# A change to a kernel

A Trainium2 kernel in raw Bass. Each change is traced through the code before it is run; then its result is given, and at the end why.

## The inputs

From the reference program:

~~~python
kernel_name = 'mk_flamingo_gated_d1_seqx_r4_97c036'
~~~

The reference program's inputs, by name, type and shape:

~~~text
x: float32 [2, 1024, 256]
ctx_1024: float32 [2, 77, 256]
mask_BxS2_bk0: bool [2, 77]
g_xattn: float32 [1]
g_ffn: float32 [1]
L0_xattn_Wq: float32 [256, 256]
L0_xattn_bq: float32 [256]
L0_xattn_Wk: float32 [512, 256]
L0_xattn_bk: float32 [512]
L0_xattn_Wfc: float32 [256, 256]
L0_xattn_bfc: float32 [256]
L0_ffn_k0: bool [512, 1024]
L0_ffn_k1: bool [1024, 1024]
L0_ffn_k2: bool [1024, 256]
L0_ffn_s0: float32 []
L0_ffn_s1: float32 []
L0_ffn_s2: float32 []
~~~

## The kernel

This version passes the check below. Parts that the changes do not touch are left out, as marked.

~~~python
from contextlib import ExitStack
import numpy as np
import concourse.bass as bass
from concourse import mybir
P = 128
B, S, D, L, H = 2, 1024, 256, 77, 1024
CHUNK = 512
NC = B * S // CHUNK
CB = S // CHUNK
T = CHUNK // P
KD = D // P
KH = H // P
BL = B * L
HB = 2 * KH
TB = 512 // D
HALVES = T // TB
HALF = CHUNK // HALVES
W1_BY_ACT = 3
WARM_UP = 9
NF = 4
N_SCALE = 2.0 ** 10
W0_SCALE = 2.0 ** -4
W1_SCALE = 2.0 ** -10
# ... lines 24 to 32 stand in the diff
    x_rows = x.rearrange("(c p t) d -> p c t d", c=NC, p=P)
    out_rows = out.rearrange("(c p t) d -> p c t d", c=NC, p=P)
    ctx = ExitStack()
    with ctx:
        def sb(name, shape, dt=f32):
            return ctx.enter_context(nc.sbuf_tensor(name, shape, dt))
# ... lines 39 to 45 stand in the diff
        wq_sb = sb("wq_sb", [P, KD, D])
        wfcT_sb = sb("wfcT_sb", [P, KD, D])
        cols = sb("cols", [P, 6])
        bfc_sb = sb("bfc_sb", [L, D])
        mask_sb = sb("mask_sb", [P, BL], u8)
        scal = sb("scal", [P, 5])
        k0_sb = sb("k0_sb", [P, 2 * KD, H], u8)
        k1_sb = sb("k1_sb", [P, KH, H], u8)
        k2_sb = sb("k2_sb", [P, KH, D], u8)
        W0 = sb("W0", [P, KD, H], f16)
        W0_top = sb("W0_top", [P, KD, H], f16)
        W0_bottom = sb("W0_bottom", [P, KD, H], f16)
        W1 = sb("W1", [P, KH, H], f16)
        W2 = sb("W2", [P, KH, D], f16)
        ident = sb("ident", [P, P])
        ones = sb("ones", [P, P])
        wq_mean = sb("wq_mean", [P, 2, KD])
        wqc = sb("wqc", [P, KD, D])
        bq_wide = sb("bq_wide", [P, KD, P])
        KT = sb("KT", [P, B, KD, L])
        VT = sb("VT", [P, B, KD, L])
        warm_up = sb("warm_up", [P, 512], f16)
        G = sb("G", [P, KD, NC, L])
        key_bias = sb("key_bias", [P, NC, L])
        V2 = sb("V2", [L, NC, D])
        gates = sb("gates", [P, 2])
        gate_x = sb("gate_x", [P, NC])
        all_masked = sb("all_masked", [P, 4, B])
# ... lines 74 to 93 stand in the diff
        h1 = [sb(f"h1_{h}", [P, KH, CHUNK], f16) for h in ("hi", "lo")]
        h2 = [sb(f"h2_{h}", [P, KH, CHUNK], f16) for h in ("hi", "lo")]
        hid = [ctx.enter_context(nc.psum_tensor(f"hid{i}", [P, 512], f32)) for i in range(NF)]
# ... lines 97 to 110 stand in the diff
        setup_step = sem("setup_step")
        wqc_done, bq_wide_done = sem("wqc_done"), sem("bq_wide_done")
        K_mm, G_mm, qb_mm, V_mm, V2_mm = sem("K_mm"), sem("G_mm"), sem("qb_mm"), sem("V_mm"), sem("V2_mm")
        key_bias_done = sem("key_bias_done")
        KT_done, VT_done, G_done, V2_done = sem("KT_done"), sem("VT_done"), sem("G_done"), sem("V2_done")
        gates_done, weight_scale_done = sem("gates_done"), sem("weight_scale_done")
# ... lines 117 to 132 stand in the diff
        def _(sp):
            sp.dma_start(wq_sb[:], wq).then_inc(wq_in, 16)
# ... lines 135 to 155 stand in the diff
            sp.wait_ge(stored, 16 * (NC - 1 + T))
# ... lines 157 to 162 stand in the diff
            nc.gpsimd.memset(ident[:], 0.0).then_inc(ident_step, 1)
            pool.wait_ge(ident_step, 1)
            nc.gpsimd.affine_select(out=ident[:], in_=ident[:], compare_op=ALU.not_equal, fill=1.0, base=0,
                                    pattern=[[-1, P]], channel_multiplier=1).then_inc(ident_step, 1)
            pool.wait_ge(weight_scale_done, 1)
            pool.wait_ge(k0_in, 16)
            for i, part in enumerate((W0_top, W0_bottom)):
                nc.gpsimd.tensor_scalar(part[:], k0_sb[:, i * KD:(i + 1) * KD], weight_scale[:, i:i + 1], 0.0,
                                        ALU.mult, ALU.add).then_inc(W0_parts_done, 1)
            pool.wait_ge(W0_parts_done, 2)
            nc.gpsimd.tensor_tensor(W0[:], W0_top[:], W0_bottom[:], ALU.add).then_inc(W0_done, 1)
            for k in range(W1_BY_ACT, KH):
                if k in (W1_BY_ACT, KH // 2):
                    pool.wait_ge(k1_in[k // (KH // 2)], 16)
                nc.gpsimd.tensor_scalar(W1[:, k], k1_sb[:, k], weight_scale[:, 2:3], weight_scale[:, 3:4],
                                        ALU.mult, ALU.add).then_inc(W1_done, 1)
            pool.wait_ge(k2_in, 16)
# ... lines 180 to 222 stand in the diff
                    nc.scalar.activation(KT[:, b, m], ps_K[:, m], ACT.Identity,
                                         bias=cols[:, m:m + 1]).then_inc(KT_done, 1)
            def evacuate_G(b):
                act.wait_ge(G_mm, b + 1)
                for c in range(b * CB, (b + 1) * CB):
                    nc.scalar.activation(G[:, :, c], ps_G, ACT.Copy).then_inc(G_done, 1)
            def evacuate_V(b):
                act.wait_ge(V_mm, b + 1)
                for m in range(KD):
                    nc.scalar.activation(VT[:, b, m], ps_V[:, m], ACT.Identity,
                                         bias=cols[:, KD + m:KD + m + 1]).then_inc(VT_done, 1)
            def scale_W1(k):
                nc.scalar.activation(W1[:, k], k1_sb[:, k], ACT.Identity, bias=weight_scale[:, 3:4],
                                     scale=weight_scale[:, 2:3]).then_inc(W1_by_act_done, 1)
            act.wait_ge(cols_in, 16)
# ... lines 238 to 359 stand in the diff
            V.scalar_tensor_tensor(signs[:, 1], scal[:, 2:4], 0.0, signs[:, 0],
                                   ALU.is_gt, ALU.subtract).then_inc(setup_step, 1)
            dve.wait_ge(setup_step, 2)
            V.tensor_scalar(weight_scale[:, 0:1], signs[:, 1, 0:1], 2 * W0_SCALE, None, ALU.mult)
            V.tensor_scalar(weight_scale[:, 1:2], signs[:, 1, 0:1], -2 * W0_SCALE, None, ALU.mult)
            V.tensor_scalar(weight_scale[:, 2:3], signs[:, 1, 1:2], 2 * W1_SCALE, None, ALU.mult)
            V.tensor_scalar(weight_scale[:, 3:4], signs[:, 1, 1:2], -W1_SCALE, None,
                            ALU.mult).then_inc(weight_scale_done, 1)
            dve.wait_ge(wq_in, 16)
            V.reduce_sum(wq_mean[:, 0], wq_sb[:], AX.X).then_inc(setup_step, 1)
            dve.wait_ge(setup_step, 3)
            V.tensor_scalar(wq_mean[:, 1], wq_mean[:, 0], -1.0 / D, None, ALU.mult).then_inc(setup_step, 1)
            dve.wait_ge(setup_step, 4)
            for k in range(KD):
                V.tensor_scalar(wqc[:, k], wq_sb[:, k], wq_mean[:, 1, k:k + 1], None,
                                ALU.add).then_inc(wqc_done, 1)
            dve.wait_ge(cols_in, 16)
            dve.wait_ge(ones_set, 1)
            for k in range(KD):
# ... lines 379 to 384 stand in the diff
                for c in range(b * CB, (b + 1) * CB):
                    V.scalar_tensor_tensor(key_bias[:, c], mask_sb[:, b * L:(b + 1) * L], MASKED, ps_qb,
                                           ALU.mult, ALU.add).then_inc(key_bias_done, 1)
            def evacuate_V2(b):
                dve.wait_ge(V2_mm, b + 1)
                for c in range(b * CB, (b + 1) * CB):
                    V.tensor_tensor(V2[:, c], ps_V2, bfc_sb[:], ALU.add).then_inc(V2_done, 1)
# ... lines 392 to 398 stand in the diff
            V.tensor_reduce(all_masked[:, 0], mask_sb[:].rearrange("p (b l) -> p b l", b=B), AX.X,
                            ALU.min).then_inc(setup_step, 1)
            dve.wait_ge(setup_step, 6)
            V.scalar_tensor_tensor(out_gate[:, 0:1], signs[:, 2, 0:1], OUT_SCALE, signs[:, 2, 1:2],
                                   ALU.mult, ALU.mult).then_inc(setup_step, 1)
            V.tensor_scalar(all_masked[:, 1], all_masked[:, 0], -1.0, 1.0, ALU.mult, ALU.add).then_inc(setup_step, 1)
            dve.wait_ge(setup_step, 8)
            V.tensor_tensor(out_gate[:, 1:2], out_gate[:, 0:1], scal[:, 4:5], ALU.mult).then_inc(setup_step, 1)
            V.reciprocal(all_masked[:, 2], all_masked[:, 1]).then_inc(setup_step, 1)
            dve.wait_ge(setup_step, 10)
            V.tensor_tensor(all_masked[:, 3], all_masked[:, 2], all_masked[:, 2], ALU.subtract).then_inc(setup_step, 1)
            dve.wait_ge(gates_done, 1)
            V.tensor_tensor(out_gate[:, 2:3], out_gate[:, 1:2], gates[:, 1:2], ALU.mult)
            dve.wait_ge(setup_step, 11)
            for c in range(NC):
                last = V.tensor_tensor(gate_x[:, c:c + 1], all_masked[:, 3, c // CB:c // CB + 1], gates[:, 0:1],
# ... lines 415 to 506 stand in the diff
                return last
            def project_K(b):
                for m in range(KD):
                    last = product(ps_K[:, m], lambda k: wkT_sb[:, k, m * P:(m + 1) * P],
                                   lambda k: ctxT_sb[:, k, b * L:(b + 1) * L])
                last.then_inc(K_mm, 1)
            def project_V(b):
                for m in range(KD):
                    last = product(ps_V[:, m], lambda k: wvT_sb[:, k, m * P:(m + 1) * P],
                                   lambda k: ctxT_sb[:, k, b * L:(b + 1) * L])
                last.then_inc(V_mm, 1)
            def fold_keys(b):
                pe.wait_ge(KT_done, KD * (b + 1))
                for m in range(KD):
                    last = product(ps_G[:, m], lambda k: wqc[:, k, m * P:(m + 1) * P], lambda k: KT[:, b, k])
                last.then_inc(G_mm, 1)
# ... lines 523 to 527 left out
            for _ in range(WARM_UP):
                nc.tensor.matmul(hid[3][:, :], warm_up[:, 0:P], warm_up[:], start=True, stop=True)
            pe.wait_ge(ctx_in, 16)
            pe.wait_ge(wk_in, 16)
            project_K(0)
            pe.wait_ge(wv_in, 16)
            project_V(0)
            pe.wait_ge(wqc_done, KD)
# ... lines 536 to 563 stand in the diff
    a = {name: np.asarray(v) for name, v in inputs.items()}
    def tiles(m):
        return np.ascontiguousarray(m.reshape(m.shape[0] // P, P, m.shape[1]).transpose(1, 0, 2))
# ... lines 567 to 573 stand in the diff
        "wq": tiles(a["L0_xattn_Wq"]),
        "wfcT": tiles(a["L0_xattn_Wfc"].T),
        "bias_cols": np.concatenate([a["L0_xattn_bk"].reshape(-1, P).T, a["L0_xattn_bq"].reshape(-1, P).T], 1),
        "bfc": a["L0_xattn_bfc"],
        "mask": a["mask_BxS2_bk0"].reshape(BL),
        "scalars": np.concatenate([a[n].reshape(1) for n in
                                   ("g_xattn", "g_ffn", "L0_ffn_s0", "L0_ffn_s1", "L0_ffn_s2")]),
        "k0": tiles(a["L0_ffn_k0"]),
        "k1": tiles(a["L0_ffn_k1"]),
        "k2": tiles(a["L0_ffn_k2"]),
# ... lines 584 to 588 left out
    out = nc.dram_tensor("out", (B * S, D), mybir.dt.float32, kind="ExternalOutput").ap()
    flamingo_kernel(nc, *args, out)
    r = run_bass_kernel_spmd(nc, [arrays], core_ids=[0])
    return r.results[0]["out"].reshape(B, S, D)
~~~

## The check

Each version is built for the chip and then run in the instruction-level simulator with its race detector on. The run must end, and the outputs must be finite and agree with the reference within bounds. A version can fail by a data race, a semaphore race, a deadlock, NaN or inf, wrong values, a read of memory that it has not written, or a refusal by the build. The simulator fills memory that was never written with NaN and refuses most reads of bytes that still belong to an earlier tile. The race detector takes semaphore waits and drains, with what follows from them, as order. Queue order serves between TensorE's matmuls and transposes, except in the row-tile case below; on another engine it does not order a compute instruction's write after an earlier compute instruction's read, whatever the distance. It also counts as data races, when nothing orders them, two engines on one PSUM bank and 32-partition quadrant, reads included; two matmuls from different row tiles of one tiling mode into one bank and quadrant; and two Pool instructions in which different Q7 cores both read or both write the same 16 partitions, the cores being counted from each operand's start partition. A wait on an engine's compute instruction covers its earlier compute instructions. Most reads of SBUF or PSUM bytes last written under another tensor's name are refused, padding included.

## Change 1, to the kernel above

~~~diff
--- before.py
+++ after.py
@@ -24,9 +24,11 @@
 OUT_SCALE = 4.0 / (N_SCALE * W0_SCALE * W1_SCALE)
 MASKED = -1e30
 EPS = 1e-5
+STAT_STEPS = 2
 RSTD_STEPS = 5
-X1_STEP = 2 + RSTD_STEPS + HALVES + 3
-ATTEND_STEPS = 2 * (2 + RSTD_STEPS) + HALVES + 3
+QUERY_STEPS = STAT_STEPS + RSTD_STEPS
+NORM_STEPS = 4 + STAT_STEPS + RSTD_STEPS
+X1_STEP = 4
 def flamingo_kernel(nc, x, xT, ctxT, wkT, wvT, wq, wfcT, bias_cols, bfc, mask, scalars, k0, k1, k2, out):
     f32, f16, u8, i32 = mybir.dt.float32, mybir.dt.float16, mybir.dt.uint8, mybir.dt.int32
     ALU, ACT, AX = mybir.AluOpType, mybir.ActivationFunctionType, mybir.AxisListType
@@ -39,7 +41,7 @@
         def sem(name):
             return ctx.enter_context(nc.semaphore(name))
         x_sb = sb("x_sb", [P, NC, T, D])
-        xT_sb = sb("xT_sb", [P, KD, CHUNK])
+        xT_sb = sb("xT_sb", [P, HALVES, KD, HALF])
         ctxT_sb = sb("ctxT_sb", [P, KD, BL])
         wkT_sb = sb("wkT_sb", [P, KD, D])
         wvT_sb = sb("wvT_sb", [P, KD, D])
@@ -74,20 +76,25 @@
         signs = sb("signs", [P, 3, 2])
         weight_scale = sb("weight_scale", [P, 5])
         out_gate = sb("out_gate", [P, 3])
-        stats = sb("stats", [P, T, 6])
-        mean_var = sb("mean_var", [P, T, 2])
-        var_eps = sb("var_eps", [P, T])
-        std = sb("std", [P, T])
-        rstd_guess = sb("rstd_guess", [P, T])
-        newton = sb("newton", [P, 2, T])
+        class Rows:
+            def __init__(self, name, n):
+                self.stats = sb(f"{name}_stats", [P, n, 6])
+                self.mean_var = sb(f"{name}_mean_var", [P, n, 2])
+                self.var_eps = sb(f"{name}_var_eps", [P, n])
+                self.std = sb(f"{name}_std", [P, n])
+                self.guess = sb(f"{name}_guess", [P, n])
+                self.newton = sb(f"{name}_newton", [P, 2, n])
+                self.rstd = sb(f"{name}_rstd", [P, n])
+                self.step = sem(f"{name}_step")
+                self.std_done = sem(f"{name}_std_done")
+        queries = Rows("queries", T)
+        norms = [Rows(f"norms{h}", TB) for h in range(HALVES)]
         wait_bearer = sb("wait_bearer", [P, 1])
-        rstd_q = sb("rstd_q", [P, T])
         scores = sb("scores", [P, T, L])
         neg_max = sb("neg_max", [P, T])
         probs = sb("probs", [P, T, L])
         prob_sum = sb("prob_sum", [P, T])
         row_scale = sb("row_scale", [P, 2, T])
-        rstd_n = sb("rstd_n", [P, T])
         probsT = sb("probsT", [L, CHUNK])
         xn = sb("xn", [P, T, D])
         nT = [sb(f"nT_{h}", [P, KD, CHUNK], f16) for h in ("hi", "lo")]
@@ -97,14 +104,15 @@
         aux = [ctx.enter_context(nc.psum_tensor(f"aux{i}", [P, 512], f32)) for i in range(4)]
         ps_K, ps_V, ps_G = (h[:, 0:L * KD].rearrange("p (a b) -> p a b", a=KD) for h in hid[0:3])
         ps_qb, ps_V2 = hid[3][:, 0:L], aux[2][0:L, 0:D]
-        ps_scores = aux[0][:, 0:T * L].rearrange("p (t l) -> p t l", t=T)
-        ps_probsT = [aux[1], aux[0]]
-        ps_nT = [aux[h][:, :].rearrange("p (k n) -> p k n", k=KD) for h in range(HALVES)]
-        ps_rows = [aux[2 + t // TB][:, (t % TB) * D:(t % TB + 1) * D] for t in range(T)]
+        ps_scores, ps_probsT, ps_rows, ps_nT = ([aux[i], aux[j]] for i, j in ((0, 3), (1, 3), (2, 3), (0, 1)))
+        ps_scores = [s[:, 0:TB * L].rearrange("p (t l) -> p t l", t=TB) for s in ps_scores]
+        ps_rows = [s[:, :].rearrange("p (t d) -> p t d", t=TB) for s in ps_rows]
+        ps_nT = [s[:, :].rearrange("p (k n) -> p k n", k=KD) for s in ps_nT]
         ctx_in, wk_in, wv_in, wq_in, wfc_in = sem("ctx_in"), sem("wk_in"), sem("wv_in"), sem("wq_in"), sem("wfc_in")
         cols_in, scal_in, mask_in, bfc_in = sem("cols_in"), sem("scal_in"), sem("mask_in"), sem("bfc_in")
         x_in = [sem(f"x_in{c}") for c in range(NC)]
-        xT_in = sem("xT_in")
+        x_in_second = sem("x_in_second")
+        xT_in = [sem(f"xT_in{h}") for h in range(HALVES)]
         k0_in, k1_in, k2_in = sem("k0_in"), [sem(f"k1_in{i}") for i in range(2)], sem("k2_in")
         ident_step = sem("ident_step")
         ones_set, warm_up_set = sem("ones_set"), sem("warm_up_set")
@@ -117,16 +125,24 @@
         W1_by_act_done = sem("W1_by_act_done")
         W0_parts_done, W0_done, W1_done, W2_done = (sem("W0_parts_done"), sem("W0_done"),
                                                      sem("W1_done"), sem("W2_done"))
-        attend_step = sem("attend_step")
-        std_done = sem("std_done")
-        scores_mm, neg_max_done, probs_done = sem("scores_mm"), sem("neg_max_done"), sem("probs_done")
-        probsT_mm, probsT_done, values_mm = sem("probsT_mm"), sem("probsT_done"), sem("values_mm")
-        xn_done, nT_mm, nT_hi_done, nT_lo_done = (sem("xn_done"), sem("nT_mm"), sem("nT_hi_done"),
-                                                  sem("nT_lo_done"))
+        def half_sems(name):
+            return [sem(f"{name}{h}") for h in range(HALVES)]
+        scores_mm, neg_max_done, probs_done = map(half_sems, ("scores_mm", "neg_max_done", "probs_done"))
+        probsT_mm, probsT_done, values_mm = map(half_sems, ("probsT_mm", "probsT_done", "values_mm"))
+        xn_done, nT_mm, nT_hi_done, nT_lo_done = map(half_sems, ("xn_done", "nT_mm", "nT_hi_done", "nT_lo_done"))
         hidden_mm, hi_done, lo_done = sem("hidden_mm"), sem("hi_done"), sem("lo_done")
         rows_mm, rows_done = sem("rows_mm"), sem("rows_done")
         stored = sem("stored")
         block = ctx.enter_context(nc.Block())
+        both = range(HALVES)
+        def tiles_of(h):
+            return range(h * TB, (h + 1) * TB)
+        def span(h):
+            return slice(h * TB, (h + 1) * TB)
+        def groups_before(c, part):
+            return HB * part if part is not None else HB * c + HB
+        def columns(part):
+            return slice(0, CHUNK) if part is None else slice(part * HALF, (part + 1) * HALF)
         def at(tensor, c):
             return tensor[:, c] if isinstance(c, int) else tensor[:, bass.ds(c, 1)]
         @block.sync
@@ -135,21 +151,31 @@
             sp.dma_start(ctxT_sb[:], ctxT).then_inc(ctx_in, 16)
             sp.dma_start(wkT_sb[:], wkT).then_inc(wk_in, 16)
             sp.dma_start(wvT_sb[:], wvT).then_inc(wv_in, 16)
-            sp.dma_start(x_sb[:, 0], x_rows[:, 0]).then_inc(x_in[0], 16)
-            sp.dma_start(xT_sb[:], xT[:, 0]).then_inc(xT_in, 16)
+            sp.dma_start(x_sb[:, 0, span(0)], x_rows[:, 0, span(0)]).then_inc(x_in[0], 16)
+            sp.dma_start(x_sb[:, 0, span(1)], x_rows[:, 0, span(1)]).then_inc(x_in_second, 16)
+            sp.dma_start(xT_sb[:, 0], xT[:, 0, 0]).then_inc(xT_in[0], 16)
             sp.dma_start(wfcT_sb[:], wfcT).then_inc(wfc_in, 16)
             sp.dma_start(k0_sb[:], k0).then_inc(k0_in, 16)
             for i in range(2):
                 part = slice(i * KH // 2, (i + 1) * KH // 2)
                 sp.dma_start(k1_sb[:, part], k1[:, part]).then_inc(k1_in[i], 16)
+            sp.dma_start(xT_sb[:, 1], xT[:, 0, 1]).then_inc(xT_in[1], 16)
             sp.dma_start(k2_sb[:], k2).then_inc(k2_in, 16)
             for c in range(1, NC):
                 sp.dma_start(x_sb[:, c], x_rows[:, c]).then_inc(x_in[c], 16)
-            with sp.Fori(0, NC - 1) as c:
-                sp.wait_ge(scores_mm, c + 1)
-                sp.dma_start(xT_sb[:], xT[:, bass.ds(c + 1, 1)]).then_inc(xT_in, 16)
+            def load_xT(c):
+                for h in both:
+                    sp.wait_ge(scores_mm[h], c)
+                    sp.dma_start(xT_sb[:, h], xT[:, c, h] if isinstance(c, int) else xT[:, bass.ds(c, 1), h])\
+                        .then_inc(xT_in[h], 16)
+            def store(c):
                 sp.wait_ge(rows_done, T * c + T)
-                sp.dma_start(out_rows[:, bass.ds(c, 1)], x_sb[:, bass.ds(c, 1)]).then_inc(stored, 16)
+                sp.dma_start(at(out_rows, c), at(x_sb, c)).then_inc(stored, 16)
+            load_xT(1)
+            store(0)
+            with sp.Fori(1, NC - 1) as c:
+                load_xT(c + 1)
+                store(c)
             for t in range(T):
                 sp.wait_ge(rows_done, T * (NC - 1) + t + 1)
                 sp.dma_start(out_rows[:, NC - 1, t], x_sb[:, NC - 1, t]).then_inc(stored, 16)
@@ -157,6 +183,8 @@
         @block.gpsimd
         def _(pool):
             nc.gpsimd.memset(warm_up[:], 0.0).then_inc(warm_up_set, 1)
+            pool.dma_start(cols[:], bias_cols).then_inc(cols_in, 16)
+            pool.dma_start(scal[:], scalars.partition_broadcast(P)).then_inc(scal_in, 16)
             pool.dma_start(mask_sb[:], mask.partition_broadcast(P)).then_inc(mask_in, 16)
             pool.dma_start(bfc_sb[:], bfc.partition_broadcast(L)).then_inc(bfc_in, 16)
             nc.gpsimd.memset(ones[:], 1.0).then_inc(ones_set, 1)
@@ -180,43 +208,49 @@
             nc.gpsimd.tensor_scalar(W2[:], k2_sb[:], 2.0, -1.0, ALU.mult, ALU.add).then_inc(W2_done, 1)
         @block.scalar
         def _(act):
-            act.dma_start(cols[:], bias_cols).then_inc(cols_in, 16)
-            act.dma_start(scal[:], scalars.partition_broadcast(P)).then_inc(scal_in, 16)
             act.preload_act_table(ACT.Sqrt)
-            def root(c, which):
-                act.wait_ge(attend_step, ATTEND_STEPS * c + (3 if which == 0 else ATTEND_STEPS - RSTD_STEPS + 1))
-                nc.scalar.activation(std[:], var_eps[:], ACT.Sqrt).then_inc(std_done, 1)
-            def exponentials(c):
-                for t in range(T):
-                    if t % TB == 0:
-                        act.wait_ge(neg_max_done, HALVES * c + t // TB + 1)
-                    nc.scalar.activation(probs[:, t], scores[:, t], ACT.Exp, bias=neg_max[:, t:t + 1], scale=1.0,
-                                         accum_out=prob_sum[:, t:t + 1]).then_inc(probs_done, 1)
-            def copy_probsT(c):
-                for h in range(HALVES):
-                    act.wait_ge(probsT_mm, HALVES * c + h + 1)
+            def root_queries(c):
+                act.wait_ge(queries.step, QUERY_STEPS * c + STAT_STEPS + 1)
+                nc.scalar.activation(queries.std[:], queries.var_eps[:], ACT.Sqrt).then_inc(queries.std_done, 1)
+            def root_norms(c, halves):
+                for h in halves:
+                    act.wait_ge(norms[h].step, NORM_STEPS * (c + 1) - RSTD_STEPS + 1)
+                    nc.scalar.activation(norms[h].std[:], norms[h].var_eps[:], ACT.Sqrt).then_inc(norms[h].std_done, 1)
+            def exponentials(c, halves):
+                for h in halves:
+                    act.wait_ge(neg_max_done[h], c + 1)
+                    for t in tiles_of(h):
+                        nc.scalar.activation(probs[:, t], scores[:, t], ACT.Exp, bias=neg_max[:, t:t + 1], scale=1.0,
+                                             accum_out=prob_sum[:, t:t + 1]).then_inc(probs_done[h], 1)
+            def copy_probsT(c, halves):
+                for h in halves:
+                    act.wait_ge(probsT_mm[h], c + 1)
                     nc.scalar.activation(probsT[:, h * HALF:(h + 1) * HALF], ps_probsT[h][0:L, 0:HALF],
-                                         ACT.Copy).then_inc(probsT_done, 1)
-            def split_hi(c):
-                for h in range(HALVES):
-                    act.wait_ge(nT_mm, HALVES * c + h + 1)
+                                         ACT.Copy).then_inc(probsT_done[h], 1)
+            def split_hi(c, halves):
+                for h in halves:
+                    act.wait_ge(nT_mm[h], c + 1)
                     nc.scalar.activation(nT[0][:, :, h * HALF:(h + 1) * HALF], ps_nT[h], ACT.Copy,
-                                         scale=N_SCALE).then_inc(nT_hi_done, 1)
-            def mlp(c, attend_next):
+                                         scale=N_SCALE).then_inc(nT_hi_done[h], 1)
+            def mlp(c, part, next_c, halves):
+                tokens = columns(part)
+                width = tokens.stop - tokens.start
                 for n in range(HB):
                     h = (h1, h2)[n // KH][0]
-                    act.wait_ge(hidden_mm, HB * c + n + 1)
-                    nc.scalar.activation(h[:, n % KH], hid[n % NF][:, :], ACT.Relu).then_inc(hi_done, 1)
-                    if attend_next and n == 8:
-                        root(c + 1, 0)
-                    if attend_next and n == 9:
-                        exponentials(c + 1)
-                    if attend_next and n == 10:
-                        copy_probsT(c + 1)
-                    if attend_next and n == 12:
-                        root(c + 1, 1)
-                    if attend_next and n == 14:
-                        split_hi(c + 1)
+                    act.wait_ge(hidden_mm, groups_before(c, part) + n + 1)
+                    nc.scalar.activation(h[:, n % KH, tokens], hid[n % NF][:, 0:width], ACT.Relu).then_inc(hi_done, 1)
+                    if halves and n == 7:
+                        if part is None:
+                            root_queries(next_c)
+                        exponentials(next_c, halves)
+                    if halves and n == 9:
+                        copy_probsT(next_c, halves)
+                    if halves and n == 12:
+                        root_norms(next_c, halves)
+                    if part == 0 and n == 14:
+                        root_queries(c + 1)
+                if halves:
+                    split_hi(next_c, halves)
             def evacuate_K(b):
                 act.wait_ge(K_mm, b + 1)
                 for m in range(KD):
@@ -238,122 +272,137 @@
             evacuate_K(0)
             evacuate_V(0)
             evacuate_G(0)
-            root(0, 0)
+            root_queries(0)
             act.preload_act_table(ACT.Exp)
             act.wait_ge(weight_scale_done, 1)
             act.wait_ge(k1_in[0], 16)
             for k in range(W1_BY_ACT - 1):
                 scale_W1(k)
-            exponentials(0)
+            exponentials(0, [0])
             act.wait_ge(scal_in, 16)
             nc.scalar.activation(gates[:], scal[:, 0:2], ACT.Tanh).then_inc(gates_done, 1)
-            copy_probsT(0)
+            copy_probsT(0, [0])
             act.preload_act_table(ACT.Sqrt)
             scale_W1(W1_BY_ACT - 1)
             evacuate_K(1)
             evacuate_V(1)
             evacuate_G(1)
-            root(0, 1)
-            split_hi(0)
-            with act.Fori(0, NC - 1) as c:
-                mlp(c, True)
-            mlp(NC - 1, False)
+            root_norms(0, [0])
+            split_hi(0, [0])
+            mlp(0, 0, 0, [1])
+            mlp(0, 1, 1, both)
+            with act.Fori(1, NC - 1) as c:
+                mlp(c, None, c + 1, both)
+            mlp(NC - 1, None, None, [])
         @block.vector
         def _(dve):
             V = nc.vector
-            def row_rstd(c, base, which, dst):
-                V.tensor_scalar(var_eps[:], mean_var[:, :, 1], EPS, None, ALU.add).then_inc(attend_step, 1)
-                dve.wait_ge(std_done, 2 * c + which + 1)
-                V.reciprocal(rstd_guess[:], std[:]).then_inc(attend_step, 1)
-                dve.wait_ge(attend_step, base + 2)
-                V.tensor_tensor(newton[:, 0], rstd_guess[:], rstd_guess[:], ALU.mult).then_inc(attend_step, 1)
-                dve.wait_ge(attend_step, base + 3)
-                V.scalar_tensor_tensor(newton[:, 1], newton[:, 0], -0.5, var_eps[:],
-                                       ALU.mult, ALU.mult).then_inc(attend_step, 1)
-                dve.wait_ge(attend_step, base + 4)
-                V.scalar_tensor_tensor(dst, newton[:, 1], 1.5, rstd_guess[:],
-                                       ALU.add, ALU.mult).then_inc(attend_step, 1)
             def tile(c, t):
                 return x_sb[:, c, t] if isinstance(c, int) else x_sb[:, bass.ds(c, 1), t]
-            def statistics(c, base):
-                for t in range(T):
-                    last = V.bn_stats(stats[:, t], tile(c, t))
-                last.then_inc(attend_step, 1)
-                dve.wait_ge(attend_step, base + 1)
+            def statistics(c, rows):
+                for r, base, tiles in rows:
+                    for i, t in enumerate(tiles):
+                        last = V.bn_stats(r.stats[:, i], tile(c, t))
+                    last.then_inc(r.step, 1)
+                for r, base, tiles in rows:
+                    dve.wait_ge(r.step, base + 1)
+                    V.tensor_copy(wait_bearer[:], scal[:, 0:1])
+                    for i, t in enumerate(tiles):
+                        last = V.bn_aggr(r.mean_var[:, i], r.stats[:, i])
+                    last.then_inc(r.step, 1)
+            def row_rstd(c, rows):
+                for r, base, _ in rows:
+                    dve.wait_ge(r.step, base)
+                    V.tensor_scalar(r.var_eps[:], r.mean_var[:, :, 1], EPS, None, ALU.add).then_inc(r.step, 1)
+                for r, base, _ in rows:
+                    dve.wait_ge(r.std_done, c + 1)
+                    V.reciprocal(r.guess[:], r.std[:]).then_inc(r.step, 1)
+                for r, base, _ in rows:
+                    dve.wait_ge(r.step, base + 2)
+                    V.tensor_tensor(r.newton[:, 0], r.guess[:], r.guess[:], ALU.mult).then_inc(r.step, 1)
+                for r, base, _ in rows:
+                    dve.wait_ge(r.step, base + 3)
+                    V.scalar_tensor_tensor(r.newton[:, 1], r.newton[:, 0], -0.5, r.var_eps[:],
+                                           ALU.mult, ALU.mult).then_inc(r.step, 1)
+                for r, base, _ in rows:
+                    dve.wait_ge(r.step, base + 4)
+                    V.scalar_tensor_tensor(r.rstd[:], r.newton[:, 1], 1.5, r.guess[:],
+                                           ALU.add, ALU.mult).then_inc(r.step, 1)
+            def query_rstd(c):
+                statistics(c, [(queries, QUERY_STEPS * c, range(T))])
+                row_rstd(c, [(queries, QUERY_STEPS * c + STAT_STEPS, range(T))])
+            def softmax_max(c, halves):
+                dve.wait_ge(queries.step, QUERY_STEPS * (c + 1))
+                for h in halves:
+                    dve.wait_ge(scores_mm[h], c + 1)
+                    for t in tiles_of(h):
+                        last = V.scalar_tensor_tensor(scores[:, t], ps_scores[h][:, t - h * TB],
+                                                      queries.rstd[:, t:t + 1], at(key_bias, c), ALU.mult, ALU.add)
+                    last.then_inc(norms[h].step, 1)
+                    dve.wait_ge(norms[h].step, NORM_STEPS * c + 1)
+                    V.reduce_max(neg_max[:, span(h)], scores[:, span(h)], AX.X, negate=True).then_inc(neg_max_done[h], 1)
+            def residual_and_norm(c, halves):
+                base = NORM_STEPS * c
+                for h in halves:
+                    dve.wait_ge(probs_done[h], TB * c + TB)
+                    V.reciprocal(row_scale[:, 0, span(h)], prob_sum[:, span(h)]).then_inc(norms[h].step, 1)
+                for h in halves:
+                    dve.wait_ge(norms[h].step, base + 2)
+                    V.tensor_scalar(row_scale[:, 1, span(h)], row_scale[:, 0, span(h)], gate_x[:, bass.ds(c, 1)],
+                                    None, ALU.mult).then_inc(norms[h].step, 1)
+                for h in halves:
+                    dve.wait_ge(norms[h].step, base + 3)
+                    dve.wait_ge(values_mm[h], c + 1)
+                    for t in tiles_of(h):
+                        last = V.scalar_tensor_tensor(tile(c, t), ps_rows[h][:, t - h * TB], row_scale[:, 1, t:t + 1],
+                                                      tile(c, t), ALU.mult, ALU.add)
+                    last.then_inc(norms[h].step, 1)
+                for h in halves:
+                    dve.wait_ge(norms[h].step, base + X1_STEP)
                 V.tensor_copy(wait_bearer[:], scal[:, 0:1])
-                for t in range(T):
-                    last = V.bn_aggr(mean_var[:, t], stats[:, t])
-                last.then_inc(attend_step, 1)
-                dve.wait_ge(attend_step, base + 2)
-            def query_rstd(c):
-                base = ATTEND_STEPS * c
-                statistics(c, base)
-                row_rstd(c, base + 2, 0, rstd_q[:])
-            def softmax_max(c):
-                base = ATTEND_STEPS * c + 2 + RSTD_STEPS
-                dve.wait_ge(attend_step, base)
-                dve.wait_ge(scores_mm, c + 1)
-                for h in range(HALVES):
-                    tiles = range(h * TB, (h + 1) * TB)
-                    for t in tiles:
-                        last = V.scalar_tensor_tensor(scores[:, t], ps_scores[:, t], rstd_q[:, t:t + 1],
-                                                      at(key_bias, c), ALU.mult, ALU.add)
-                    last.then_inc(attend_step, 1)
-                    dve.wait_ge(attend_step, base + h + 1)
-                    V.reduce_max(neg_max[:, tiles[0]:tiles[-1] + 1], scores[:, tiles[0]:tiles[-1] + 1], AX.X,
-                                 negate=True).then_inc(neg_max_done, 1)
-            def residual_and_norm(c):
-                base = ATTEND_STEPS * c + 2 + RSTD_STEPS + HALVES
-                dve.wait_ge(probs_done, T * c + T)
-                V.reciprocal(row_scale[:, 0], prob_sum[:]).then_inc(attend_step, 1)
-                dve.wait_ge(attend_step, base + 1)
-                V.tensor_scalar(row_scale[:, 1], row_scale[:, 0], gate_x[:, bass.ds(c, 1)], None,
-                                ALU.mult).then_inc(attend_step, 1)
-                dve.wait_ge(attend_step, base + 2)
-                for t in range(T):
-                    if t % TB == 0:
-                        dve.wait_ge(values_mm, HALVES * c + t // TB + 1)
-                    last = V.scalar_tensor_tensor(tile(c, t), ps_rows[t], row_scale[:, 1, t:t + 1], tile(c, t),
-                                                  ALU.mult, ALU.add)
-                last.then_inc(attend_step, 1)
-                dve.wait_ge(attend_step, base + 3)
-                V.tensor_copy(wait_bearer[:], scal[:, 0:1])
-                statistics(c, base + 3)
-                row_rstd(c, base + 5, 1, rstd_n[:])
-                dve.wait_ge(attend_step, base + 5 + RSTD_STEPS)
-                for t in range(T):
-                    V.tensor_scalar(xn[:, t], tile(c, t), mean_var[:, t, 0:1], rstd_n[:, t:t + 1],
-                                    ALU.subtract, ALU.mult).then_inc(xn_done, 1)
-            def split_lo(c):
-                for h in range(HALVES):
-                    cols_h = slice(h * HALF, (h + 1) * HALF)
-                    dve.wait_ge(nT_hi_done, HALVES * c + h + 1)
-                    V.scalar_tensor_tensor(nT[1][:, :, cols_h], ps_nT[h], N_SCALE, nT[0][:, :, cols_h],
-                                           ALU.mult, ALU.subtract).then_inc(nT_lo_done, 1)
-            def output_rows(c, t, rows):
-                V.scalar_tensor_tensor(tile(c, t), rows, out_gate[:, 2:3], tile(c, t),
-                                       ALU.mult, ALU.add).then_inc(rows_done, 1)
-            def mlp(c, attend_next):
+                statistics(c, [(norms[h], base + X1_STEP, tiles_of(h)) for h in halves])
+                row_rstd(c, [(norms[h], base + X1_STEP + STAT_STEPS, tiles_of(h)) for h in halves])
+                for h in halves:
+                    dve.wait_ge(norms[h].step, base + NORM_STEPS)
+                    for i, t in enumerate(tiles_of(h)):
+                        V.tensor_scalar(xn[:, t], tile(c, t), norms[h].mean_var[:, i, 0:1], norms[h].rstd[:, i:i + 1],
+                                        ALU.subtract, ALU.mult).then_inc(xn_done[h], 1)
+            def split_lo(c, halves):
+                for h in halves:
+                    tokens = slice(h * HALF, (h + 1) * HALF)
+                    dve.wait_ge(nT_hi_done[h], c + 1)
+                    V.scalar_tensor_tensor(nT[1][:, :, tokens], ps_nT[h], N_SCALE, nT[0][:, :, tokens],
+                                           ALU.mult, ALU.subtract).then_inc(nT_lo_done[h], 1)
+            def mlp(c, part, next_c, halves):
+                tokens = columns(part)
+                width = tokens.stop - tokens.start
                 for n in range(HB):
                     hi, lo = (h1, h2)[n // KH]
-                    dve.wait_ge(hi_done, HB * c + n + 1)
-                    V.scalar_tensor_tensor(lo[:, n % KH], hid[n % NF][:, :], 0.0, hi[:, n % KH],
+                    dve.wait_ge(hi_done, groups_before(c, part) + n + 1)
+                    V.scalar_tensor_tensor(lo[:, n % KH, tokens], hid[n % NF][:, 0:width], 0.0, hi[:, n % KH, tokens],
                                            ALU.max, ALU.subtract).then_inc(lo_done, 1)
-                    if attend_next and n == 8:
+                    if halves and n == 7:
+                        if part is None:
+                            query_rstd(next_c)
+                        softmax_max(next_c, halves)
+                    if halves and n == 10:
+                        residual_and_norm(next_c, halves)
+                    if part == 0 and n == 13:
+                        dve.wait_ge(x_in[c + 1], 16)
                         query_rstd(c + 1)
-                        softmax_max(c + 1)
-                    if attend_next and n == 11:
-                        residual_and_norm(c + 1)
-                    if attend_next and n == 14:
-                        split_lo(c + 1)
-                for t in range(T):
-                    if attend_next:
-                        if t % TB == 0:
-                            dve.wait_ge(rows_mm, HALVES * c + t // TB + 1)
-                        output_rows(c, t, ps_rows[t])
-                    else:
-                        dve.wait_ge(rows_mm, HALVES * (NC - 1) + t + 1)
-                        output_rows(c, t, hid[t][:, 0:D])
+                if halves:
+                    split_lo(next_c, halves)
+                for h in both if part is None else [part]:
+                    for i, t in enumerate(tiles_of(h)):
+                        if halves:
+                            if i == 0:
+                                dve.wait_ge(rows_mm, HALVES * c + h + 1)
+                            rows = ps_rows[h][:, i]
+                        else:
+                            dve.wait_ge(rows_mm, HALVES * c + t + 1)
+                            rows = hid[t][:, 0:D]
+                        V.scalar_tensor_tensor(tile(c, t), rows, out_gate[:, 2:3], tile(c, t),
+                                               ALU.mult, ALU.add).then_inc(rows_done, 1)
             dve.wait_ge(scal_in, 16)
             V.tensor_scalar(signs[:, 0], scal[:, 2:4], 0.0, None, ALU.is_lt).then_inc(setup_step, 1)
             dve.wait_ge(setup_step, 1)
@@ -379,6 +428,7 @@
                 V.tensor_scalar(bq_wide[:, k], ones[:], cols[:, 2 * KD + k:2 * KD + k + 1], None,
                                 ALU.mult).then_inc(bq_wide_done, 1)
             dve.wait_ge(x_in[0], 16)
+            dve.wait_ge(x_in_second, 16)
             query_rstd(0)
             def add_mask(b):
                 dve.wait_ge(qb_mm, b + 1)
@@ -392,7 +442,7 @@
             dve.wait_ge(mask_in, 16)
             add_mask(0)
             dve.wait_ge(key_bias_done, CB)
-            softmax_max(0)
+            softmax_max(0, [0])
             dve.wait_ge(bfc_in, 16)
             evacuate_V2(0)
             V.tensor_tensor(signs[:, 2], signs[:, 1], scal[:, 2:4], ALU.mult).then_inc(setup_step, 1)
@@ -415,92 +465,102 @@
                                        ALU.add)
             last.then_inc(setup_step, 1)
             dve.wait_ge(setup_step, 12)
-            residual_and_norm(0)
+            residual_and_norm(0, [0])
             add_mask(1)
             evacuate_V2(1)
-            split_lo(0)
-            for c in range(1, NC):
+            split_lo(0, [0])
+            mlp(0, 0, 0, [1])
+            dve.wait_ge(key_bias_done, NC)
+            mlp(0, 1, 1, both)
+            for c in range(2, NC):
                 dve.wait_ge(x_in[c], 16)
-            dve.wait_ge(key_bias_done, NC)
-            with dve.Fori(0, NC - 1) as c:
-                mlp(c, True)
-            mlp(NC - 1, False)
+            with dve.Fori(1, NC - 1) as c:
+                mlp(c, None, c + 1, both)
+            mlp(NC - 1, None, None, [])
         @block.tensor
         def _(pe):
-            def query_scores(c):
-                pe.wait_ge(xT_in, 16 * c + 16)
-                for t in range(T):
+            def query_scores(c, halves):
+                for h in halves:
+                    pe.wait_ge(xT_in[h], 16 * c + 16)
+                    for i in range(TB):
+                        for k in range(KD):
+                            g = G[:, k, c] if isinstance(c, int) else G[:, k, bass.ds(c, 1)]
+                            last = nc.tensor.matmul(ps_scores[h][:, i], xT_sb[:, h, k, i * P:(i + 1) * P], g,
+                                                    start=(k == 0), stop=(k == KD - 1))
+                    last.then_inc(scores_mm[h], 1)
+            def transpose_probs(c, halves):
+                for h in halves:
+                    for i, t in enumerate(tiles_of(h)):
+                        pe.wait_ge(probs_done[h], TB * c + i + 1)
+                        last = nc.tensor.transpose(ps_probsT[h][0:L, i * P:(i + 1) * P], probs[:, t], ident[:])
+                    last.then_inc(probsT_mm[h], 1)
+            def attend_values(c, halves):
+                for h in halves:
+                    pe.wait_ge(probsT_done[h], c + 1)
+                    for i, t in enumerate(tiles_of(h)):
+                        last = nc.tensor.matmul(ps_rows[h][:, i], probsT[:, t * P:(t + 1) * P], at(V2, c),
+                                                start=True, stop=True)
+                    last.then_inc(values_mm[h], 1)
+            def transpose_xn(c, halves):
+                for h in halves:
+                    pe.wait_ge(xn_done[h], TB * c + TB)
                     for k in range(KD):
-                        g = G[:, k, c] if isinstance(c, int) else G[:, k, bass.ds(c, 1)]
-                        last = nc.tensor.matmul(ps_scores[:, t], xT_sb[:, k, t * P:(t + 1) * P], g,
-                                                start=(k == 0), stop=(k == KD - 1))
-                last.then_inc(scores_mm, 1)
-            def transpose_probs(c):
-                for t in range(T):
-                    h, i = t // TB, t % TB
-                    pe.wait_ge(probs_done, T * c + t + 1)
-                    last = nc.tensor.transpose(ps_probsT[h][0:L, i * P:(i + 1) * P], probs[:, t], ident[:])
-                    if i == TB - 1:
-                        last.then_inc(probsT_mm, 1)
-            def attend_values(c):
-                for t in range(T):
-                    if t % TB == 0:
-                        pe.wait_ge(probsT_done, HALVES * c + t // TB + 1)
-                    last = nc.tensor.matmul(ps_rows[t][:, :], probsT[:, t * P:(t + 1) * P], at(V2, c),
-                                            start=True, stop=True)
-                    if t % TB == TB - 1:
-                        last.then_inc(values_mm, 1)
-            def transpose_xn(c):
-                for h in range(HALVES):
-                    pe.wait_ge(xn_done, T * c + TB * (h + 1))
-                    for k in range(KD):
-                        for i in range(TB):
-                            last = nc.tensor.transpose(ps_nT[h][:, k, i * P:(i + 1) * P],
-                                                       xn[:, h * TB + i, k * P:(k + 1) * P], ident[:])
-                    last.then_inc(nT_mm, 1)
-            def mlp(c, attend_next):
+                        for i, t in enumerate(tiles_of(h)):
+                            last = nc.tensor.transpose(ps_nT[h][:, k, i * P:(i + 1) * P], xn[:, t, k * P:(k + 1) * P],
+                                                       ident[:])
+                    last.then_inc(nT_mm[h], 1)
+            def mlp(c, part, next_c, halves):
+                before, tokens = groups_before(c, part), columns(part)
+                width = tokens.stop - tokens.start
+                own = both if part is None else [part]
                 for m in range(KH):
                     if m >= NF:
-                        pe.wait_ge(lo_done, HB * c + m - NF + 1)
-                    for part, ready in enumerate((nT_hi_done, nT_lo_done)):
+                        pe.wait_ge(lo_done, before + m - NF + 1)
+                    for i, ready in enumerate((nT_hi_done, nT_lo_done)):
                         if m == 0:
-                            pe.wait_ge(ready, HALVES * c + HALVES)
+                            for h in own:
+                                pe.wait_ge(ready[h], c + 1)
                         for k in range(KD):
-                            last = nc.tensor.matmul(hid[m % NF][:, :], W0[:, k, m * P:(m + 1) * P], nT[part][:, k],
-                                                    start=(k == 0 and part == 0), stop=(k == KD - 1 and part == 1))
+                            last = nc.tensor.matmul(hid[m % NF][:, 0:width], W0[:, k, m * P:(m + 1) * P],
+                                                    nT[i][:, k, tokens],
+                                                    start=(k == 0 and i == 0), stop=(k == KD - 1 and i == 1))
                     last.then_inc(hidden_mm, 1)
-                pe.wait_ge(W1_by_act_done, W1_BY_ACT)
-                pe.wait_ge(W1_done, KH - W1_BY_ACT)
+                if halves:
+                    query_scores(next_c, halves)
+                if part == 0:
+                    pe.wait_ge(W1_by_act_done, W1_BY_ACT)
+                    pe.wait_ge(W1_done, KH - W1_BY_ACT)
                 for m in range(KH):
-                    if attend_next and m == 1:
-                        query_scores(c + 1)
-                    if attend_next and m == 3:
-                        transpose_probs(c + 1)
-                    if attend_next and m == 4:
-                        attend_values(c + 1)
-                    if attend_next and m == 7:
-                        transpose_xn(c + 1)
-                    pe.wait_ge(lo_done, HB * c + KH + m - NF + 1)
-                    for part, ready in enumerate((hi_done, lo_done)):
+                    if halves and m == 2:
+                        transpose_probs(next_c, halves)
+                    if halves and m == 3:
+                        attend_values(next_c, halves)
+                    pe.wait_ge(lo_done, before + KH + m - NF + 1)
+                    for i, ready in enumerate((hi_done, lo_done)):
                         for k in range(KH):
                             if m == 0:
-                                pe.wait_ge(ready, HB * c + k + 1)
-                            last = nc.tensor.matmul(hid[m % NF][:, :], W1[:, k, m * P:(m + 1) * P], h1[part][:, k],
-                                                    start=(k == 0 and part == 0), stop=(k == KH - 1 and part == 1))
+                                pe.wait_ge(ready, before + k + 1)
+                            last = nc.tensor.matmul(hid[m % NF][:, 0:width], W1[:, k, m * P:(m + 1) * P],
+                                                    h1[i][:, k, tokens],
+                                                    start=(k == 0 and i == 0), stop=(k == KH - 1 and i == 1))
                     last.then_inc(hidden_mm, 1)
-                pe.wait_ge(W2_done, 1)
-                if not attend_next:
-                    pe.wait_ge(lo_done, HB * c + HB - NF + 1)
-                for t in range(T):
-                    rows = ps_rows[t] if attend_next else hid[t][:, 0:D]
-                    for part, ready in enumerate((hi_done, lo_done)):
-                        for k in range(KH):
-                            if t == 0:
-                                pe.wait_ge(ready, HB * c + KH + k + 1)
-                            last = nc.tensor.matmul(rows, h2[part][:, k, t * P:(t + 1) * P], W2[:, k],
-                                                    start=(k == 0 and part == 0), stop=(k == KH - 1 and part == 1))
-                    if not attend_next or t % TB == TB - 1:
-                        last.then_inc(rows_mm, 1)
+                if halves:
+                    transpose_xn(next_c, halves)
+                if part == 0:
+                    pe.wait_ge(W2_done, 1)
+                if not halves:
+                    pe.wait_ge(lo_done, before + HB - NF + 1)
+                for h in own:
+                    for j, t in enumerate(tiles_of(h)):
+                        rows = ps_rows[h][:, j] if halves else hid[t][:, 0:D]
+                        for i, ready in enumerate((hi_done, lo_done)):
+                            for k in range(KH):
+                                if t == own[0] * TB:
+                                    pe.wait_ge(ready, before + KH + k + 1)
+                                last = nc.tensor.matmul(rows, h2[i][:, k, t * P:(t + 1) * P], W2[:, k],
+                                                        start=(k == 0 and i == 0), stop=(k == KH - 1 and i == 1))
+                        if not halves or j == TB - 1:
+                            last.then_inc(rows_mm, 1)
             def product(dst, lhsT, rhs):
                 for k in range(KD):
                     last = nc.tensor.matmul(dst, lhsT(k), rhs(k), start=(k == 0), stop=(k == KD - 1))
@@ -536,28 +596,30 @@
             pe.wait_ge(bq_wide_done, KD)
             fold_keys(0)
             pe.wait_ge(G_done, 1)
-            query_scores(0)
+            query_scores(0, [0])
             pe.wait_ge(wfc_in, 16)
             fold_values(0)
             pe.wait_ge(ident_step, 2)
-            transpose_probs(0)
+            transpose_probs(0, [0])
             pe.wait_ge(V2_done, CB)
-            attend_values(0)
+            attend_values(0, [0])
             project_K(1)
             project_V(1)
             pe.wait_ge(G_done, CB)
             pe.wait_ge(key_bias_done, CB)
             fold_keys(1)
-            pe.wait_ge(attend_step, X1_STEP)
+            pe.wait_ge(norms[0].step, X1_STEP)
             fold_values(1)
-            transpose_xn(0)
+            transpose_xn(0, [0])
             pe.wait_ge(key_bias_done, NC)
             pe.wait_ge(V2_done, NC)
             pe.wait_ge(G_done, NC)
             pe.wait_ge(W0_done, 1)
-            with pe.Fori(0, NC - 1) as c:
-                mlp(c, True)
-            mlp(NC - 1, False)
+            mlp(0, 0, 0, [1])
+            mlp(0, 1, 1, both)
+            with pe.Fori(1, NC - 1) as c:
+                mlp(c, None, c + 1, both)
+            mlp(NC - 1, None, None, [])
 def kernel(**inputs):
     import concourse.bacc as bacc
     from concourse.bass_utils import run_bass_kernel_spmd
@@ -567,7 +629,7 @@
     x = a["x"].reshape(B * S, D)
     arrays = {
         "x": x,
-        "xT": x.reshape(NC, P, T, KD, P).transpose(4, 0, 3, 2, 1).reshape(P, NC, KD, CHUNK),
+        "xT": x.reshape(NC, P, HALVES, TB, KD, P).transpose(5, 0, 2, 4, 3, 1).reshape(P, NC, HALVES, KD, HALF),
         "ctxT": tiles(a["ctx_1024"].reshape(BL, D).T),
         "wkT": tiles(a["L0_xattn_Wk"][:D].T),
         "wvT": tiles(a["L0_xattn_Wk"][D:].T),
~~~

### Trace

1. Hunks in order. Constants: NC=4, CB=2, T=4, KD=2, KH=8, HB=16, TB=2, HALVES=2, HALF=256.
- Constants: QUERY_STEPS=7, NORM_STEPS=11, X1_STEP=4.
- `xT_sb` becomes [P,2,2,256]; the host layout follows.
- Row statistics get separate buffers and semaphores: `queries`, `norms[0]`, `norms[1]`.
- PSUM: scores aux0/aux3, probsT aux1/aux3, rows aux2/aux3, nT aux0/aux1.
- Semaphores per half; `x_in_second`; `groups_before`, `columns`.
- SP: chunk 0 loads split, `load_xT`, `store`, first trip peeled.
- The `cols` and `scal` DMAs move to Pool.
- ACT, DVE and PE: chunk 0 runs as two half passes, `mlp(0,0,0,[1])` and `mlp(0,1,1,both)`, then `Fori(1,3)`, then `mlp(3,None,None,[])`.

2. Group counts. `groups_before` gives 0 and 16 for the parts, 32 for c=1, 48 for c=2, 64 for c=3. Each call adds 16 to `hidden_mm`, `hi_done` and `lo_done`, so the bases agree. `rows_mm`: part 0 gives 1, part 1 gives 2, c=1 gives 3 and 4, c=2 gives 5 and 6, c=3 gives 7 to 10. DVE waits `HALVES*c+h+1`, then `6+t+1`. `rows_done` is 4 per chunk. All match.

3. Step semaphores. `queries.step` takes 2 statistics steps, then `var_eps` at 7c+3, which is ACT's wait; `rstd` is 7c+7, the wait in `softmax_max`. `norms[h].step`: scores 1, reciprocal 2, scale 3, residual 4, stats 5 and 6, `var_eps` 7, `rstd` 11. ACT waits 11(c+1)-4 = 11c+7. Queries run once per chunk: setup (0), part 0 (1), c=1 (2), c=2 (3), and `root_queries` pairs with each. Counts are exact.

4. Could the interleave deadlock? ACT n=7 needs `neg_max_done`, which needs DVE n=7 and `query_scores`; PE issues those after layer 1, with no wait on later groups. PE m=2 needs `probs_done` (ACT after n=7). PE m=3 needs `probsT_done` (ACT after n=9, group 9 issued at m=1). DVE n=10 needs `values_mm` and `std_done`. ACT reaches `root_norms` after group 12, which is PE m=4, waiting `lo_done` +9; DVE gave +11 before blocking. In part 0, DVE n=13 needs `root_queries` after group 14, PE m=6 waiting +11, satisfied. `transpose_xn`, `split_hi`, `split_lo` follow in chain. `xT_in[1]` and `x_in[1]` are plain setup DMAs; `load_xT(2)` follows `store(0)`, which needs only the rows of parts 0 and 1. No cycle appears.

5. aux3 now holds four roles for half 1. Scores1 are read by DVE before `neg_max_done[1]`; `transpose_probs` waits `probs_done[1]`, downstream of it. ACT's copy of probsT1 precedes `probsT_done[1]`, awaited by `attend_values`. DVE's residual read precedes `xn_done[1]`, awaited by `transpose_xn` before the final rows matmuls in part 1 and in the loop. In part 0 only aux2 takes final rows; its residual read lies before the setup `xn_done[0]`.

6. Does the next `query_scores` write aux3 over the previous output rows? In c=1 it follows layer 1, where m=4 waits `lo_done >= before+1`. DVE increments that after its previous `mlp` ended, output rows included. The same wait covers the `split_lo` reads of aux0 and aux1. In part 1, aux3's last reader is part 0's residual, also earlier on DVE. Closed.

7. aux0 and aux1 as nT. `ps_nT[0]` overwrites scores0, read by DVE before `xn_done[0]`. `ps_nT[1]` overwrites probsT0, whose ACT read precedes `probsT_done[0]`, already awaited by PE. `split_lo` waits `nT_hi_done[h]`, so ACT and DVE never share a bank; while ACT reads aux1, DVE reads aux0. In part 0, aux1's prior reader is the setup `copy_probsT(0,[0])`, awaited in setup.

8. Start of a pass: hid[m] for m<4 has no `lo_done` wait. In the loop, the previous pass's rows matmuls have waited up to `lo_done` +16, which is DVE n=15. For part 1, part 0's rows matmuls have waited up to `lo_done` +16, which is part 0's n=15. For part 0, `G_done >= NC` and `key_bias_done >= NC` cover hid2 and hid3, and ACT's K and V reads come before `evacuate_G(1)`. In the last pass, hid[t] for t=1..3 is covered by the t=0 waits up to `lo_done` +16.

9. nT in SBUF. In part 0, `split_hi(0,[1])` writes columns 256:512, which part 0 does not read. Part 1 reads them after its waits. `split_hi(1,both)` follows `nT_mm`, issued by PE after layer 1, and a wait covers earlier PE work. Ordered.

10. h1 and h2. ACT writes `h2` of part 1 in columns 256:512, disjoint from part 0's reads. In c=1 the write of `h2` group 8 waits on `hidden_mm`, issued after the previous pass's rows matmuls. DVE's earlier read of `hi` is covered through PE's `lo_done` waits.

11. Same-engine write after read on DVE. `queries.rstd` is rewritten by `query_rstd(1)` at part 0 n=13; its reader is `softmax_max(0,[1])` at n=7, followed by the wait on `norms[1].step >= 1`. `mean_var` of `norms[h]` is read by the `xn` ops; the next `bn_aggr` follows waits on later DVE increments. `xn` half h is rewritten after PE's transposes: `values_mm[h]` of the next chunk is a later PE increment. `wait_bearer` is written twice in a row, a write after write that the old `residual_and_norm` had only with a wait between; now `tensor_copy`, `bn_stats`, wait on `r.step`, `tensor_copy`, so a wait still lies between. With both halves, the two copies inside the second loop are separated by the wait `norms[1].step >= base+1`, whose increment sits on a `bn_stats` issued before the first copy. That wait does not cover the first copy.

12. Following that: the sequence is copy A, `bn_aggr` for half 0, wait on an older `bn_stats`, copy B. Both write `wait_bearer` on DVE. The check says queue order on a non-PE engine does not order a write after an earlier read; it names no allowance for write after write, while listing waits and drains as order. In the old code every pair of copies had a covering wait, for instance in `residual_and_norm`: copy, `bn_stats` increment, wait, copy. The new pair A, B has none. The Trainium skill does not say how a same-engine write after write is judged. It first occurs in `residual_and_norm(1, both)` in part 1. This stays a real but unsettled risk; both copies write identical values.

13. Moved DMAs. `cols_in` and `scal_in` keep their waits on ACT and DVE. They are plain and broadcast fp32 loads, like the `mask` load beside them. `xT_sb[:, h]` reloads wait `scores_mm[h] >= c`, one DMA in flight per semaphore. `query_rstd(0)` waits both x halves. `store(c)` waits all four rows.

14. Host layout: axes (c,p,h,tb,k,q) become (q,c,h,k,tb,p), so column `i*P+p` of half h is tile `h*TB+i`, row p, matching `x_rows`. `key_bias` and `V2` for chunk 1 are ready by the `NC` waits. ACT's `probs` rewrite follows `neg_max_done`, downstream of `scores_mm`, a later PE increment than the old transposes. SBUF growth is small.

15. Weighing. Counts, bank hand-overs and layout close. The riskiest new cross-engine access, `query_scores` into aux3, is closed by `pe.wait_ge(lo_done, before + m - NF + 1)`. The one unordered pair is the double write of `wait_bearer` on one in-order queue, and the stated rule singles out write after read, not write after write. The forecast is a pass, with a data race at that pair as the main alternative.

Verdict before the run: it passes the check (chance of passing: 62 in 100).

### Result

The version failed with a data race.

~~~text
RaceCondition: Single-core race (core 0)
WRITE(wait_bearer) without proper synchronization with prior op WRITE(wait_bearer) which is DVE instruction #151, but this WRITE is only synchronized with DVE instructions through #150.
Prior Instruction I-685 : DVE TensorCopy wait:S[norms0_step]>=16 out=[dt.float32@wait_bearer_set:[[1, 128], [1, 1]]] in=[dt.float32@scal_set:[[5, 128], [1, 1]]] 
Current Instruction I-689 : DVE TensorCopy wait:S[norms1_step]>=16 out=[dt.float32@wait_bearer_set:[[1, 128], [1, 1]]] in=[dt.float32@scal_set:[[5, 128], [1, 1]]] 
~~~

## Trying a fix

Step 12 of the trace found this fault: its copies A and B are I-685 and I-689, whose waits `norms0_step` and `norms1_step` at 16 are 11 + 4 + 1. Coverage ends at DVE #150, one short of copy A, #151. A repair needs one copy after both waits.

~~~diff
--- before.py
+++ after.py
@@ -307,5 +307,6 @@
                 for r, base, tiles in rows:
                     dve.wait_ge(r.step, base + 1)
-                    V.tensor_copy(wait_bearer[:], scal[:, 0:1])
+                V.tensor_copy(wait_bearer[:], scal[:, 0:1])
+                for r, base, tiles in rows:
                     for i, t in enumerate(tiles):
                         last = V.bn_aggr(r.mean_var[:, i], r.stats[:, i])
~~~

Each `statistics` call now writes `wait_bearer` once, after waits on every `bn_stats` group. The copy in `residual_and_norm` precedes those groups, so their increments cover it, and later copies follow waits on `bn_aggr` or later steps. Both halves' statistics are complete before either `bn_aggr`. No semaphore count or buffer changes. The remaining risk is a second fault in the overlapped loop that this stop hid; the recounted hand-overs make a pass more likely. Chance of passing: 80 in 100.

The patched version passed the check.

The run confirms that one copy behind both waits removes the reported race; the patched version was not run on a chip. The patch cures the fault and keeps the rest of the change. It gives up one overlap: half 0's `bn_aggr` no longer starts before half 1's `bn_stats` are complete. "A repair needs one copy after both waits" is too narrow: a wait on half 0's `bn_aggr` before the second copy would also order the pair.

## Why change 1 failed

The rule comes from the check and the message: between compute instructions queue order is granted only to TensorE's matmuls and transposes, the row-tile case apart, so two DVE writes of the same bytes need a covering wait or a drain between them. In the old kernel `statistics` held one copy, and a wait on an instruction later than the previous copy always came before it.

Only the checker objects: both copies write the same values, and no printed line reads `wait_bearer`.

The trace in hindsight. Steps 11 and 12 found the exact pair and its first occurrence. Step 12 then called it "a real but unsettled risk", and step 15 dismissed it because "the stated rule singles out write after read, not write after write".

That assumed, unchecked, that DVE queue order orders two writes. The check names waits and drains as order and, between compute instructions, grants queue order only to TensorE's matmuls and transposes, the row-tile case apart. With no allowance and no covering wait, the pair is unordered on every schedule, so the forecast should have been a failure by a data race. Identical values bear on the chip, not on the detector.

One slip in step 13: `mask_sb` is `u8`, so the `mask` load is no fp32 precedent for the moved DMAs. The counts in steps 2 to 4 recount correctly, and the patched version passed with them unchanged.

To carry over. When per-item steps on VectorE, or on another engine than TensorE, are regrouped into a loop over several items, check every shared scratch destination, dummy copies included: under this race detector the second write needs a wait that covers the first write, a drain between the two, or bytes of its own. Where one write can stand behind all the waits, the second write can go.
